# A change to a kernel

A Trainium2 kernel in raw Bass. Each change is traced through the code before it is run; then its result is given, and at the end why.

## The inputs

From the reference program:

~~~python
kernel_name = 'mk_vit_tower_cls_d1_tok_img768_r4_f83ebf'
~~~

The reference program's inputs, by name, type and shape:

~~~text
x: float32 [16, 3, 128, 128]
cls_tok: float32 [1, 1, 192]
L0_tok_W: float32 [192, 768]
L0_tok_b: float32 [192]
L0_attn_qkv_w: float32 [192, 576]
L0_attn_qkv_b: float32 [576]
L0_attn_proj_w: float32 [192, 192]
L0_attn_proj_b: float32 [192]
L0_ffn_Wg: float32 [192, 8]
L0_ffn_bg: float32 [8]
L0_ffn_W1: float32 [8, 192, 768]
L0_ffn_b1: float32 [8, 768]
L0_ffn_W2: float32 [8, 768, 192]
L0_ffn_b2: float32 [8, 192]
~~~

## The kernel

This version passes the check below. Parts that the changes do not touch are left out, as marked.

~~~python
import concourse.bass as bass
from concourse import mybir
from contextlib import ExitStack
F32 = mybir.dt.float32
U32 = mybir.dt.uint32
I32 = mybir.dt.int32
BF16 = mybir.dt.bfloat16
ALU = mybir.AluOpType
ACT = mybir.ActivationFunctionType
AX = mybir.AxisListType
B = 16
C_IN, IMG, PATCH = 3, 128, 16
NPATCH = (IMG // PATCH) ** 2
N = NPATCH + 1
D = 192
DH_, DL_ = 128, D - 128
KT = PATCH * PATCH * C_IN // 128
H, DH = 12, 16
HH = H // 2
CH = HH * DH
VA = DH + 1
XW = N + VA
PAIRS = B // 2
ITERS = 6
E, HID = 8, 768
MT = HID // 128
TILES = PAIRS + 1
NTOK = B * N
ROWS = 128
TOPK = 2
SLOTS = 128
ST = (TOPK * NTOK + E * (SLOTS - 1)) // SLOTS
G = TOPK * TILES
# ... lines 34 to 36 left out
EPS = 1e-5
# ... lines 38 to 40 left out
class Area:
    def __init__(self, tensor):
        self.tensor, self.used = tensor, 0
    def take(self, n):
        self.used += n
        return self.tensor[:, self.used - n:self.used]
    def again(self):
        self.used = 0
def build(nc, xp, cls_tok, tok_w, tok_b, qkv_w, qk_b, v_b, proj_w, proj_b, wg, bg, w1, b1, w2, b2, out):
    ctx = ExitStack()
    with ctx:
        def sb(name, shape, dt=F32):
            return ctx.enter_context(nc.sbuf_tensor(name, shape, dt))
        def sem(name):
            return ctx.enter_context(nc.semaphore(name))
        tokw = sb("tokw", [128, KT, D])
        tokb = sb("tokb", [128, D])
# ... lines 58 to 65 left out
        wg_h = sb("wg_h", [DH_, E])
        wg_l = sb("wg_l", [DL_, E])
        bgb = sb("bgb", [128, E])
        ident = sb("ident", [128, 128])
        ones = sb("ones", [1, N])
        mask = sb("mask", [CH, HH])
        hid = sb("hid", [128, TILES, D])
# ... lines 73 to 80 stand in the diff
        xT_l = sb("xT_l", [DL_, 2, N])
        qT = [front.take(4 * N).rearrange("p (f m n) -> p f m n", f=2, m=2) for s in range(2)]
        kT = [front.take(4 * N)[0:CH].rearrange("p (f m n) -> p f m n", f=2, m=2) for s in range(2)]
        spare = sb("spare", [128, 4 * HH * N])
        kbd = [t.rearrange("p (f m h n) -> p f m h n", f=2, m=2, h=HH) for t in (front.take(4 * HH * N), spare[:, :])]
# ... lines 86 to 91 left out
        wall = sb("wall", [ROWS, B * H, VA])
        csum = sb("csum", [N, B * H])
        mx2 = sb("mx2", [N, 2])
        grow = sb("grow", [1, 4])
# ... lines 96 to 101 stand in the diff
        V = [spare[0:N, HH * N * c:HH * N * (c + 1)].rearrange("p (h n) -> p h n", n=N) for c in range(4)]
        Fin = [area.take(HH * N).rearrange("p (h n) -> p h n", n=N) for c in range(4)]
        den = sb("den", [N, 2, H])
        rden = sb("rden", [N, 2, H])
        ctxv = sb("ctxv", [N, 2, D])
        cT_h = sb("cT_h", [DH_, 2, NPATCH])
# ... lines 108 to 119 stand in the diff
        ysum = area.take(D)
        yout = [area.take(D) for p in range(2)]
# ... lines 122 to 129 stand in the diff
        topf = sb("topf", [128, TILES, TOPK])
        gk = sb("gk", [128, 4, TILES])
        chosen = sb("chosen", [128, TOPK, TILES, E])
# ... lines 133 to 167 left out
        token_of = sb("token_of", [128, 2, TOPK, TILES], BF16)
        npad_row = sb("npad_row", [128, 1])
        tri_e = sb("tri_e", [128, E, E])
        before = sb("before", [128, 128])
        before_b = sb("before_b", [128, 128], BF16)
        ones_b = sb("ones_b", [128, 128], BF16)
        w1h = big[:, 0:E * HID].rearrange("p (e n) -> p e n", e=E)
        w1l = big[0:DL_ + 1, E * HID:2 * E * HID].rearrange("p (e n) -> p e n", e=E)
        w2a = sb("w2a", [128, E, MT * D])
        x2_rows = nc.dram_tensor("x2_rows", (NTOK, D), F32).ap()
        sums = nc.dram_tensor("sums", (NTOK + SLOTS, D), F32).ap()
        sx = [ctx.enter_context(nc.psum_tensor(f"sx{m}", [128, 2, 512], F32)) for m in range(2)]
        bank = [ctx.enter_context(nc.psum_tensor(f"bank{b}", [128, 512], F32)) for b in range(4)]
        half_heads = [sx[m][0:N, :, 0:HH * N].rearrange("p b (h n) -> p b h n", n=N) for m in range(2)]
        gram = [sx[m][0:N, :, 0:HH * XW].rearrange("p b (h n) -> p b h n", n=XW) for m in range(2)]
        HP, HTP = sx
        XP, YP = bank[0], bank[1:3]
        P = [sx[c // 2][0:N, c % 2, 0:HH * N] for c in range(4)]
# ... lines 186 to 196 stand in the diff
            sem(n) for n in ("emb_done", "emb_free", "stat_ok", "mv_ok"))
        eps_ok, sqrt_ok, rstd_ok = (sem(n) for n in ("eps_ok", "sqrt_ok", "rstd_ok"))
        xncls_ok, clsT_done, clsT_ok, xn_ok, xnT_done, xT_ok = (
            sem(n) for n in ("xncls_ok", "clsT_done", "clsT_ok", "xn_ok", "xnT_done", "xT_ok"))
        qk_done, v_done, q_ok, k_ok, kbd_ok, vx_ok = (
            sem(n) for n in ("qk_done", "v_done", "q_ok", "k_ok", "kbd_ok", "vx_ok"))
# ... lines 203 to 209 left out
        t_ok, p1_done, qs_ok, sm_ok, v_ok, p2_done, fin_ok = (
            sems(n, 4) for n in ("t_ok", "p1_done", "qs_ok", "sm_ok", "v_ok", "p2_done", "fin_ok"))
        hb_ok, wv_done, den_ok, rden_ok, ctx_ok, ctxT_done, cT_ok, proj_done, h2_ok, stat2_ok, mv2_ok = (
            sem(n) for n in ("hb_ok", "wv_done", "den_ok", "rden_ok", "ctx_ok", "ctxT_done", "cT_ok", "proj_done",
                             "h2_ok", "stat2_ok", "mv2_ok"))
        eps2_ok, sqrt2_ok, rstd2_ok, x2_ok, x2T_done, x2T_ok = (
            sem(n) for n in ("eps2_ok", "sqrt2_ok", "rstd2_ok", "x2_ok", "x2T_done", "x2T_ok"))
        logit_done, logit_ok, top_ok, topi_ok, topf_ok, gdiff_ok, gexp_ok = (
            sem(n) for n in ("logit_done", "logit_ok", "top_ok", "topi_ok", "topf_ok", "gdiff_ok", "gexp_ok"))
        token_ok, inp_idx_ok, b2_in, ysum_ok, gsplit_ok, found_ok = (
            sem(n) for n in ("token_ok", "inp_idx_ok", "b2_in", "ysum_ok", "gsplit_ok", "found_ok"))
        chosen_ok, count_ok, total_done, rank_done = (
            sem(n) for n in ("chosen_ok", "count_ok", "total_done",
                             "rank_done"))
        sge_ok, in_j_ok, slot_p_ok, in_p_ok, val_ok = (
# ... lines 225 to 240 stand in the diff
            return [(dram[(2 * t + m) * N + 1:(2 * t + m + 1) * N, :], slice(m * NPATCH, (m + 1) * NPATCH))
                    for m in range(2)]
# ... lines 243 to 272 stand in the diff
        @block.gpsimd
        def _(pool):
            pool.memset(ident[:, :], 0.0).then_inc(ident_zero, 1)
            pool.memset(mask[:, :], 1.0).then_inc(mask_one, 1)
            pool.memset(tri_e[:, :, :], 1.0).then_inc(tri_ok, 1)
            pool.memset(before[:, :], 1.0).then_inc(before_ok, 1)
# ... lines 279 to 281 left out
            for m in range(2):
                pool.wait_ge(eidx_ok, 5 + m)
                pool.iota(i_img[m * NPATCH:(m + 1) * NPATCH, 0:PAIRS], pattern=[[2, PAIRS]], base=m,
                          channel_multiplier=0).then_inc(eidx_ok, 1)
            pool.wait_ge(eidx_ok, 7)
            pool.iota(i_img[:, PAIRS:TILES], pattern=[[0, 1]], base=0, channel_multiplier=1).then_inc(eidx_ok, 1)
            for m in range(2):
                pool.wait_ge(eidx_ok, 8 + m)
                pool.iota(i_tok[m * NPATCH:(m + 1) * NPATCH], pattern=[[0, 1]], base=1,
# ... lines 291 to 298 stand in the diff
            pool.wait_ge(mask_one, 1)
            pool.affine_select(out=mask[:, :], in_=mask[:, :], compare_op=ALU.is_ge, fill=0.0, base=0,
                               pattern=[[-DH, HH]], channel_multiplier=1).then_inc(mask_half, 1)
# ... lines 302 to 306 left out
                               pattern=[[1, E], [-1, E]], channel_multiplier=0).then_inc(tri_ok, 1)
            pool.wait_ge(before_ok, 1)
            pool.affine_select(out=before[:, :], in_=before[:, :], compare_op=ALU.is_ge, fill=0.0, base=-1,
# ... lines 310 to 315 stand in the diff
                    pool.tensor_tensor(
                        kbd[s][0:CH, f], kT[s][:, f].unsqueeze(2).broadcast_to([CH, 2, HH, N]),
                        mask[:, :].unsqueeze(1).unsqueeze(3).broadcast_to([CH, 2, HH, N]), ALU.mult,
# ... lines 319 to 335 left out
            def gather(j):
                if j >= XINS:
                    pool.wait_ge(xe_done, j - XINS + 1)
                pool.indirect_dma_start(out=xin[j % XINS], out_offset=None, in_=x2_rows,
# ... lines 340 to 349 stand in the diff
                    pool.wait_ge(add_out, 16 * j)
                pool.indirect_dma_start(out=sums, out_offset=bass.IndirectOffsetOnAxis(ap=idx_add[:, j:j + 1], axis=0),
                                        in_=yout[j % 2], in_offset=None, compute_op=ALU.add).then_inc(add_out, 16)
# ... lines 353 to 355 left out
        def _(act):
            for dst, src in ((tokb[:, :], tok_b.partition_broadcast(128)),
                             (wqkv_h[:, :], qkv_w[0:DH_, :]), (wqkv_l[:, :], qkv_w[DH_:D, :]),
                             (qkb[:, :], qk_b), (vb[:, :], v_b.partition_broadcast(128)),
                             (wp_h[:, :], proj_w[0:DH_, :]), (wp_l[:, :], proj_w[DH_:D, :]),
                             (pb[:, :], proj_b.partition_broadcast(128)),
                             (wg_h[:, :], wg[0:DH_, :]), (wg_l[:, :], wg[DH_:D, :]),
# ... lines 363 to 370 stand in the diff
            act.wait_ge(clsT_done, 1)
            for k, (dst, rows) in enumerate(((xT_h, DH_), (xT_l, DL_))):
                act.copy(dst[:, :, NPATCH], bank[0][0:rows, k * 16:k * 16 + 2]).then_inc(clsT_ok, 1)
# ... lines 374 to 405 left out
            def attention(i, s, first, more):
                if more:
                    transposed_x(i + 1)
                if not first:
                    transpose_out(i - 1, 1)
                exponential(i, 0)
                if more:
                    qk_out(i + 1, 1 - s)
                if not first:
                    gram_out(i - 1, 1)
                transpose_out(i, 0)
                gram_out(i, 0)
# ... lines 418 to 423 stand in the diff
                attention(2 * ii + 2, 0, False, True)
            attention(PAIRS - 1, 1, False, False)
            transpose_out(PAIRS - 1, 1)
            gram_out(PAIRS - 1, 1)
            def square_out(g):
                for c in range(4):
                    act.wait_ge(p1_done[c], g + 1)
                    act.mul(Qs[c][0:N, :, :].rearrange("p h n -> p (h n)"), P[c], BETA).then_inc(qs_ok[c], 1)
            def context_out(j):
                act.wait_ge(ctxT_done, j + 1)
                for k, (dst, dstc, rows) in enumerate(((cT_h, cTc_h, DH_), (cT_l, cTc_l, DL_))):
                    settled(act)
# ... lines 436 to 456 stand in the diff
                act.wait_ge(xe_done, j + 1)
                if not isinstance(j, int) or j:
                    act.wait_ge(l1_done, j)
                act.copy(xe_h, XP[:, 0:SLOTS]).then_inc(xe_ok, 1)
                act.copy(xe_l[0:DL_], XP[0:DL_, SLOTS:2 * SLOTS]).then_inc(xe_ok, 1)
# ... lines 462 to 473 left out
            hidden_out(ST - 1)
        @block.vector
        def _(dve):
            dve.memset(ones[:, :], 1.0).then_inc(ones_ok, 1)
            dve.memset(mv[:, :, :], 1.0).then_inc(mv_init, 1)
# ... lines 479 to 508 stand in the diff
                    rows = 128 if t < PAIRS else B
                    dve.bn_aggr(dst[0:rows, t, :], stats[0:rows, t, :]).then_inc(mv_sem, 1)
                dve.wait_ge(mv_sem, TILES)
            with dve.Fori(0, PAIRS // 2) as it:
# ... lines 513 to 526 left out
            dve.tensor_scalar(xncls[:, :], hid[0:B, PAIRS, :], mv[0:B, PAIRS, 0:1], rstd[0:B, PAIRS:TILES],
                              ALU.subtract, ALU.mult).then_inc(xncls_ok, 1)
            def normalise(i):
                if not isinstance(i, int) or i:
                    dve.wait_ge(xnT_done, i)
                dve.tensor_scalar(xn[:, :], hid[:, i, :], mv[:, i, 0:1], rstd[:, i:i + 1] if isinstance(i, int) else
# ... lines 533 to 538 stand in the diff
                                  AX.X, ALU.max).then_inc(rmax_ok, 1)
                dve.wait_ge(rmax_ok, 2 * i + m + 1)
# ... lines 541 to 552 left out
            def column_sums(i, m):
                dve.wait_ge(xtv_ok, 2 * i + m + 1)
                settled(dve)
                dve.tensor_reduce(csum[:, bass.ds((2 * i + m) * H, H)], xtv[m][0:N, :, 0:N],
                                  AX.X, ALU.add).then_inc(csum_ok, 1)
            def attention(i, first, norm):
                maximum(i, 0)
                values(i, 0)
                if not first:
# ... lines 562 to 571 stand in the diff
            attention(PAIRS - 2, False, False)
            attention(PAIRS - 1, False, False)
            column_sums(PAIRS - 1, 1)
            dve.wait_ge(csum_ok, B)
# ... lines 576 to 593 left out
            def start(j, c):
                dve.tensor_scalar(T[c][0:N, :, :], gall[:, bass.ds((4 * j + c) * HH, HH), :], cscale[:, 0:1], None,
                                  ALU.mult).then_inc(t_ok[c], 1)
            def middle(g, c):
                dve.wait_ge(qs_ok[c], g + 1)
                dve.scalar_tensor_tensor(Sm[c][0:N, :, :].rearrange("p h n -> p (h n)"),
                                         T[c][0:N, :, :].rearrange("p h n -> p (h n)"), 28.0 * KAPPA, P[c],
                                         ALU.mult, ALU.add).then_inc(sm_ok[c], 1)
            def close(g, c, dst, done):
                dve.wait_ge(p2_done[c], g + 1)
                dve.wait_ge(v_ok[c], g + 1)
                dve.scalar_tensor_tensor(dst[c][0:N, :, :].rearrange("p h n -> p (h n)"),
                                         V[c][:, :, :].rearrange("p h n -> p (h n)"), CV, P[c],
                                         ALU.mult, ALU.add).then_inc(done[c], 1)
            def context(j):
                dve.wait_ge(wv_done, j + 1)
                prod = bank[0][0:N, 0:2 * H * VA].rearrange("p (g v) -> p g v", v=VA)
                dve.tensor_scalar(den[:, :, :].rearrange("p m h -> p (m h)"), prod[:, :, VA - 1],
                                  -0.25 / KAPPA, 1e-8, ALU.mult, ALU.max).then_inc(den_ok, 1)
                dve.wait_ge(den_ok, j + 1)
                dve.reciprocal(rden[:, :, :], den[:, :, :]).then_inc(rden_ok, 1)
                dve.wait_ge(rden_ok, j + 1)
                dve.scalar_tensor_tensor(
# ... lines 617 to 653 stand in the diff
            with dve.Fori(1, PAIRS - 1) as j:
# ... lines 655 to 683 stand in the diff
            dve.tensor_copy(topf[:, :, :], topi[:, :, 0:TOPK]).then_inc(topf_ok, 1)
            dve.wait_ge(topf_ok, 1)
            dve.wait_ge(gexp_ok, 1)
            dve.tensor_scalar(gk[:, 0, :], gk[:, 1, :], 1.0, None, ALU.add).then_inc(gate_step, 1)
# ... lines 688 to 802 left out
        def _(pe):
            def two(dst, st_h, st_l, mv_h, mv_l):
# ... lines 805 to 818 stand in the diff
            pe.transpose(bank[0][:, 0:B], xncls[:, 0:DH_], ident[0:B, 0:B])
            pe.transpose(bank[0][0:DL_, B:2 * B], xncls[:, DH_:D], ident[0:B, 0:B]).then_inc(clsT_done, 1)
            pe.wait_ge(clsT_ok, 2)
            def transpose_x(i):
                pe.wait_ge(xn_ok, i + 1)
                if not isinstance(i, int) or i:
                    pe.wait_ge(xT_ok, 2 * i)
                    pe.wait_ge(k_ok, 2 * i)
                pe.transpose(bank[0][:, 0:128], xn[:, 0:DH_], ident[:, :])
                pe.transpose(bank[0][0:DL_, 128:256], xn[:, DH_:D], ident[:, :]).then_inc(xnT_done, 1)
# ... lines 829 to 843 left out
            def scores(i, s, m):
# ... lines 845 to 850 left out
                for f in range(2):
                    last = pe.matmul(sx[m][0:N, f, 0:HH * N], qT[s][:, f, m, :],
                                     kbd[s][:, f, m, :, :].rearrange("p h n -> p (h n)"), start=True, stop=True)
                last.then_inc(score_done, 1)
            def transposes(i, m):
                pe.wait_ge(exp_ok, 2 * i + m + 1)
                for h in range(H):
                    last = pe.transpose(sx[m][0:N, h // HH, N * (h % HH):N * (h % HH) + N], xexp[m][:, h, :],
                                        ident[0:N, 0:N])
                last.then_inc(xt_done, 1)
            def products(i, m):
                pe.wait_ge(xtv_ok, 2 * i + m + 1)
                pe.wait_ge(vx_ok, 2 * i + m + 1)
                for h in range(H):
# ... lines 865 to 874 stand in the diff
                    project_qk(i + 1)
                if not first:
                    products(i - 1, 1)
                transposes(i, 0)
                if more:
                    project_v(i + 1, 0)
                scores(i, s, 1)
# ... lines 882 to 897 stand in the diff
            pe.wait_ge(ones_ok, 1)
            for a in range(2):
                last = pe.transpose(bank[2][0:1, a * N:a * N + N], mx2[:, a:a + 1], ident[0:N, 0:N])
            last.then_inc(gmaxT_done, 1)
            pe.wait_ge(gscale_ok, 1)
            pe.matmul(bank[2][0:N, 256:257], ones[:, :], grow2[0:1, 1:2], start=True, stop=True).then_inc(gbc_done, 1)
            def square(g, c):
                pe.wait_ge(t_ok[c], g + 1)
                for h in range(HH):
                    last = pe.matmul(P[c][:, N * h:N * h + N], T[c][:, h, :], T[c][:, h, :], start=True, stop=True)
                last.then_inc(p1_done[c], 1)
            def product(g, c):
                pe.wait_ge(qs_ok[c], g + 1)
                pe.wait_ge(sm_ok[c], g + 1)
                for h in range(HH):
                    last = pe.matmul(P[c][:, N * h:N * h + N], Qs[c][:, h, :], Sm[c][:, h, :], start=True, stop=True)
                last.then_inc(p2_done[c], 1)
            def apply(j):
                for c in range(4):
                    pe.wait_ge(fin_ok[c], j + 1)
                    for h in range(HH):
                        n = HH * c + h
                        last = pe.matmul(bank[0][0:N, VA * n:VA * n + VA], Fin[c][:, h, :],
                                         wall[:, bass.ds(2 * H * j + n, 1), :].rearrange("p a v -> p (a v)"),
                                         start=True, stop=True)
                last.then_inc(wv_done, 1)
            def transpose_context(j):
                pe.wait_ge(ctx_ok, j + 1)
                for m in range(2):
                    pe.transpose(bank[1][:, N * m:N * m + N], ctxv[:, m, 0:DH_], ident[0:N, 0:N])
                    last = pe.transpose(bank[1][0:DL_, 130 + N * m:130 + N * m + N], ctxv[:, m, DH_:D],
                                        ident[0:N, 0:N])
                last.then_inc(ctxT_done, 1)
            def project_context(j):
# ... lines 932 to 982 stand in the diff
            rank = bank[1][:, 0:G * E].rearrange("p (g e) -> p g e", e=E)
            pe.matmul(rank, before_b[:, :], chosen_b[:, :, :], start=True, stop=False)
            for g in range(G - 1):
                last = pe.matmul(rank[:, g + 1:G, :], ones_b[:, :],
# ... lines 987 to 989 left out
            def by_slot(dst, values):
                for g in range(G):
                    rows = 128 if g % TILES < PAIRS else B
                    last = pe.matmul(dst, in_p[0:rows, g, :], values[0:rows, g, :], start=(g == 0), stop=(g == G - 1))
# ... lines 994 to 1085 left out
~~~

## The check

Each version is built for the chip and then run in the instruction-level simulator with its race detector on. The run must end, and the outputs must be finite and agree with the reference within bounds. A version can fail by a data race, a semaphore race, a deadlock, NaN or inf, wrong values, a read of memory that it has not written, or a refusal by the build. The simulator fills memory that was never written with NaN and refuses most reads of bytes that still belong to an earlier tile.

## Change 1, to the kernel above

~~~diff
--- before.py
+++ after.py
@@ -73,8 +73,7 @@
         mv = sb("mv", [128, TILES, 2])
         rstd = sb("rstd", [128, TILES])
         stat = sb("stat", [128, TILES, 6])
-        front = Area(sb("front", [128, 2 * (KT * 128 + 2 * H * N + H * XW) + 4 * HH * N + 16 * N]))
-        patch = [front.take(KT * 128).rearrange("p (k n) -> p k n", k=KT) for s in range(2)]
+        front = Area(sb("front", [128, 2 * (2 * H * N + H * XW) + 4 * HH * N + 16 * N]))
         xn = sb("xn", [128, D])
         xncls = sb("xncls", [B, D])
         xT_h = sb("xT_h", [DH_, 2, N])
@@ -96,6 +95,8 @@
         grow2 = sb("grow2", [1, 2])
         cscale = sb("cscale", [N, 1])
         area = Area(sb("area", [ROWS, 16 * HH * N]))
+        patch = [area.take(KT * 128).rearrange("p (k n) -> p k n", k=KT) for t in range(PAIRS)]
+        area.again()
         T = [area.take(HH * N).rearrange("p (h n) -> p h n", n=N) for c in range(4)]
         Qs = [area.take(HH * N).rearrange("p (h n) -> p h n", n=N) for c in range(4)]
         Sm = [area.take(HH * N).rearrange("p (h n) -> p h n", n=N) for c in range(4)]
@@ -108,12 +109,12 @@
         cT_l = sb("cT_l", [DL_, 2, NPATCH])
         cTc_h = sb("cTc_h", [DH_, B])
         cTc_l = sb("cTc_l", [DL_, B])
-        mv2 = sb("mv2", [128, TILES, 2])
-        rstd2 = sb("rstd2", [128, TILES])
-        stat2 = sb("stat2", [128, TILES, 6])
+        stat2 = sb("stat2", [128, 2, 6])
+        mv2 = sb("mv2", [128, 2, 2])
+        std2 = sb("std2", [128, 2])
+        rstd2 = sb("rstd2", [128, 2])
         area.again()
         front.again()
-        x2 = area.take(TILES * D).rearrange("p (t d) -> p t d", d=D)
         hs = area.take(HID)
         hT = area.take(HID).rearrange("p (m n) -> p m n", m=MT)
         xin = [area.take(D) for p in range(XINS)]
@@ -122,8 +123,9 @@
         xe_h = area.take(SLOTS)
         xe_l = area.take(SLOTS)[0:DL_ + 1]
         b2t = front.take(E * D).rearrange("p (e d) -> p e d", e=E)
-        x2T_h = front.take(NTOK)
-        x2T_l = front.take(NTOK)[0:DL_]
+        x2 = [front.take(D) for k in range(2)]
+        x2T_h = front.take(128)
+        x2T_l = front.take(128)[0:DL_]
         logit = sb("logit", [128, TILES, E])
         top = sb("top", [128, TILES, 8])
         topi = sb("topi", [128, TILES, 8], U32)
@@ -186,11 +188,11 @@
         def sems(prefix, n):
             return [sem(f"{prefix}{k}") for k in range(n)]
         w_in, consts_in = sem("w_in"), sem("consts_in")
-        patch_in, cls_in = sems("patch_in", 2), sem("cls_in")
+        patch_in, cls_in = sems("patch_in", PAIRS), sem("cls_in")
         ident_zero, ident_ok, mask_one, mask_half, mask_ok, eidx_ok, tri_ok, before_ok = (
             sem(n) for n in ("ident_zero", "ident_ok", "mask_one", "mask_half", "mask_ok", "eidx_ok", "tri_ok",
                              "before_ok"))
-        zero_ok, tiles_zero = sem("zero_ok"), sem("tiles_zero")
+        zero_ok, rows_zero, tiles_zero = sem("zero_ok"), sem("rows_zero"), sem("tiles_zero")
         ones_ok, mv_init, qbs_ok, logit_zero = (
             sem(n) for n in ("ones_ok", "mv_init", "qbs_ok", "logit_zero"))
         emb_done, emb_free, stat_ok, mv_ok = (
@@ -225,16 +227,18 @@
             sem(n) for n in ("sge_ok", "in_j_ok", "slot_p_ok", "in_p_ok", "val_ok"))
         inv_done, pad_ok, idx_ok, gslot_ok, tcmp_ok, texp_ok, texpi_ok, xones_ok = (
             sem(n) for n in ("inv_done", "pad_ok", "idx_ok", "gslot_ok", "tcmp_ok", "texp_ok", "texpi_ok", "xones_ok"))
-        w2_in, w1_in, x2_out, sums_init, add_out, out_done = (
-            sem(n) for n in ("w2_in", "w1_in", "x2_out", "sums_init", "add_out", "out_done"))
+        w2_in, w1_in, rows_out, add_out, out_done = (
+            sem(n) for n in ("w2_in", "w1_in", "rows_out", "add_out", "out_done"))
         get_in = sems("get_in", XINS)
         scale_step, place_step, gate_step = (sem(n) for n in ("scale_step", "place_step", "gate_step"))
         xe_done, xe_ok, l1_done, h_ok, hT_done, hT_ok, l2_done, y_ok = (
             sem(n) for n in ("xe_done", "xe_ok", "l1_done", "h_ok", "hT_done", "hT_ok", "l2_done", "y_ok"))
         block = ctx.enter_context(nc.Block())
         CONSTS = 11 * 16
-        def settled(eng):
-            eng.wait_ge(consts_in, CONSTS)
+        def settled(eng, fact=0):
+            eng.wait_ge(*((consts_in, CONSTS), (w_in, 16), (cls_in, 16))[fact])
+        def rows_before(t):
+            return 16 + 64 * t
         def by_row(dram, t):
             if t == PAIRS:
                 return [(dram[0:NTOK, :].rearrange("(i n) d -> i n d", n=N)[:, 0, :], slice(0, B))]
@@ -243,30 +247,34 @@
         @block.sync
         def _(sp):
             sp.dma_start(tokw[:, :, :], tok_w).then_inc(w_in, 16)
-            sp.dma_start(patch[0][:, :, :], xp[0]).then_inc(patch_in[0], 16)
-            sp.dma_start(patch[1][:, :, :], xp[1]).then_inc(patch_in[1], 16)
+            for t in range(PAIRS):
+                sp.dma_start(patch[t][:, :, :], xp[t]).then_inc(patch_in[t], 16)
             sp.dma_start(hid[0:B, PAIRS, :], cls_tok[0, 0:1, :].partition_broadcast(B)).then_inc(cls_in, 16)
-            with sp.Fori(1, PAIRS // 2) as it:
-                for p in range(2):
-                    sp.wait_ge(emb_done, 2 * it + p - 1)
-                    sp.dma_start(patch[p][:, :, :], xp[2 * it + p]).then_inc(patch_in[p], 16)
+            sp.wait_ge(emb_done, PAIRS)
             sp.dma_start(w2a[:, :, :], w2).then_inc(w2_in, 16)
+            sp.wait_ge(consts_in, CONSTS)
+            sp.dma_start(sums[NTOK:NTOK + SLOTS, :], tokb[:, :]).then_inc(rows_out, 16)
             for c in range(4):
-                sp.wait_ge(t_ok[c], ITERS * (PAIRS - 1) + 1)
-            sp.dma_start(w1h, w1[:, 0:DH_, :].rearrange("e p n -> p e n")).then_inc(w1_in, 16)
-            sp.dma_start(w1l[0:DL_], w1[:, DH_:D, :].rearrange("e p n -> p e n")).then_inc(w1_in, 16)
-            sp.dma_start(w1l[DL_:DL_ + 1], b1.rearrange("e n -> (e n)").unsqueeze(0).rearrange(
-                "a (e n) -> a e n", e=E)).then_inc(w1_in, 16)
+                sp.wait_ge(t_ok[c], 1)
             sp.dma_start(b2t, b2.rearrange("e d -> (e d)").partition_broadcast(128).rearrange(
                 "p (e d) -> p e d", e=E)).then_inc(b2_in, 16)
-            for t in range(TILES):
+            def token_rows(t):
                 sp.wait_ge(x2_ok, t + 1)
                 for rows, part in by_row(x2_rows, t):
-                    sp.dma_start(rows, x2[part, t, :]).then_inc(x2_out, 16)
-            for t in range(TILES):
+                    sp.dma_start(rows, x2[t // PAIRS][part, :]).then_inc(rows_out, 16)
                 for rows, part in by_row(sums, t):
-                    sp.dma_start(rows, hid[part, t, :]).then_inc(sums_init, 16)
-            sp.dma_start(sums[NTOK:NTOK + SLOTS, :], hid[:, 0, :]).then_inc(sums_init, 16)
+                    sp.dma_start(rows, hid[part, t, :]).then_inc(rows_out, 16)
+            for t in range(PAIRS - 1):
+                token_rows(t)
+                if t == PAIRS - 3:
+                    for c in range(4):
+                        sp.wait_ge(t_ok[c], ITERS * (PAIRS - 1) + 1)
+                    sp.dma_start(w1h, w1[:, 0:DH_, :].rearrange("e p n -> p e n")).then_inc(w1_in, 16)
+                    sp.dma_start(w1l[0:DL_], w1[:, DH_:D, :].rearrange("e p n -> p e n")).then_inc(w1_in, 16)
+                    sp.dma_start(w1l[DL_:DL_ + 1], b1.rearrange("e n -> (e n)").unsqueeze(0).rearrange(
+                        "a (e n) -> a e n", e=E)).then_inc(w1_in, 16)
+            for t in (PAIRS - 1, PAIRS):
+                token_rows(t)
             sp.wait_ge(add_out, 16 * ST)
             sp.dma_start(out.rearrange("b n d -> (b n) d"), sums[0:NTOK, :]).then_inc(out_done, 16)
             sp.wait_ge(out_done, 16)
@@ -291,8 +299,6 @@
                           channel_multiplier=1).then_inc(eidx_ok, 1)
             pool.wait_ge(eidx_ok, 10)
             pool.iota(i_pad, pattern=[[0, 1]], base=NTOK, channel_multiplier=1).then_inc(eidx_ok, 1)
-            for tile in T + Qs + Sm + Fin:
-                pool.memset(tile[:, :, :], 0.0).then_inc(tiles_zero, 1)
             pool.wait_ge(ident_zero, 1)
             pool.affine_select(out=ident[:, :], in_=ident[:, :], compare_op=ALU.not_equal, fill=1.0, base=0,
                                pattern=[[-1, 128]], channel_multiplier=1).then_inc(ident_ok, 1)
@@ -310,6 +316,15 @@
                                pattern=[[1, 128]], channel_multiplier=-1).then_inc(before_ok, 1)
             pool.wait_ge(eidx_ok, 11)
             pool.tensor_copy(iota_f[:, :], iota_i[:, :]).then_inc(eidx_ok, 1)
+            pool.wait_ge(eidx_ok, 12)
+            for s in range(2):
+                pool.memset(qT[s][CH:ROWS], 0.0).then_inc(rows_zero, 1)
+                pool.memset(kbd[s][CH:ROWS], 0.0).then_inc(rows_zero, 1)
+            pool.wait_ge(rows_zero, 4)
+            pool.memset(wall[:, :, :], 0.0).then_inc(rows_zero, 1)
+            pool.wait_ge(emb_done, PAIRS)
+            for tile in T + Qs + Sm + Fin:
+                pool.memset(tile[:, :, :], 0.0).then_inc(tiles_zero, 1)
             def spread_k(i, s):
                 pool.wait_ge(k_ok, 2 * i + 2)
                 for f in range(2):
@@ -340,10 +355,9 @@
                                         in_offset=bass.IndirectOffsetOnAxis(ap=idx_get[:, j:j + 1], axis=0),
                                         ).then_inc(get_in[j % XINS], 16)
             pool.wait_ge(idx_ok, 2)
-            pool.wait_ge(x2_out, 16 * (2 * PAIRS + 1))
+            pool.wait_ge(rows_out, rows_before(PAIRS) + 32)
             for j in range(XINS):
                 gather(j)
-            pool.wait_ge(sums_init, 16 * (2 * PAIRS + 2))
             for j in range(ST):
                 pool.wait_ge(y_ok, j + 1)
                 if j:
@@ -363,8 +377,6 @@
                              (bgb[:, :], bg.partition_broadcast(128))):
                 act.dma_start(dst, src).then_inc(consts_in, 16)
             act.wait_ge(consts_in, CONSTS)
-            act.wait_ge(zero_ok, 7)
-            act.wait_ge(tiles_zero, 16)
             act.mul(qbs[:, :], qkb[:, 0:2], DH ** -0.5).then_inc(qbs_ok, 1)
             act.wait_ge(eps_ok, 1)
             act.activation(rstd[:, :], rstd[:, :], ACT.Sqrt).then_inc(sqrt_ok, 1)
@@ -418,6 +430,8 @@
                 exponential(i, 1)
             transposed_x(0)
             qk_out(0, 0)
+            act.wait_ge(rows_zero, 5)
+            act.wait_ge(zero_ok, 2)
             attention(0, 0, True, True)
             with act.Fori(0, PAIRS // 2 - 1) as ii:
                 attention(2 * ii + 1, 1, False, True)
@@ -436,21 +450,31 @@
                     src = bank[1][0:rows, 130 * k:130 * k + 130].rearrange("p (m n) -> p m n", m=2)
                     act.copy(dst[:, :, :], src[:, :, 0:NPATCH]).then_inc(cT_ok, 1)
                     act.copy(dstc[:, bass.ds(2 * j, 2)], src[:, :, NPATCH]).then_inc(cT_ok, 1)
+            act.wait_ge(tiles_zero, 16)
             with act.Fori(0, ITERS) as g:
                 square_out(g)
-            with act.Fori(1, PAIRS) as j:
-                with act.Fori(0, ITERS) as it:
-                    square_out(ITERS * j + it)
-                context_out(j - 1)
-            context_out(PAIRS - 1)
-            act.wait_ge(eps2_ok, 1)
-            act.activation(rstd2[:, :], rstd2[:, :], ACT.Sqrt).then_inc(sqrt2_ok, 1)
-            for t in range(TILES):
-                rows = 128 if t < PAIRS else B
+            def deviation(t, k):
+                act.wait_ge(eps2_ok, t + 1)
+                settled(act)
+                act.activation(std2[:, k:k + 1], std2[:, k:k + 1], ACT.Sqrt).then_inc(sqrt2_ok, 1)
+            def transposed_x2(t, rows):
                 act.wait_ge(x2T_done, t + 1)
                 for k, (dst, r) in enumerate(((x2T_h, DH_), (x2T_l, DL_))):
-                    act.copy(dst[:, 128 * t:128 * t + rows],
-                             bank[t % 2][0:r, 128 * k:128 * k + rows]).then_inc(x2T_ok, 1)
+                    act.copy(dst[:, 0:rows], bank[3][0:r, 128 * k:128 * k + rows]).then_inc(x2T_ok, 1)
+            with act.Fori(1, PAIRS) as j:
+                for it in range(ITERS):
+                    square_out(ITERS * j + it)
+                    if it == 1:
+                        context_out(j - 1)
+                    if it == 3:
+                        deviation(j - 1, 0)
+                    if it == 4:
+                        transposed_x2(j - 1, 128)
+            context_out(PAIRS - 1)
+            deviation(PAIRS - 1, 0)
+            deviation(PAIRS, 1)
+            transposed_x2(PAIRS - 1, 128)
+            transposed_x2(PAIRS, B)
             act.wait_ge(gdiff_ok, 1)
             act.activation(gk[:, 1, :], gk[:, 0, :], ACT.Exp).then_inc(gexp_ok, 1)
             def tokens_out(j):
@@ -479,30 +503,14 @@
             dve.memset(mv2[:, :, :], 1.0).then_inc(mv_init, 1)
             dve.memset(chosen[:, :, :, :], 0.0).then_inc(mv_init, 1)
             dve.memset(ones_b[:, :], 1.0).then_inc(mv_init, 1)
-            dve.wait_ge(before_ok, 2)
-            dve.tensor_copy(before_b[:, :], before[:, :]).then_inc(mv_init, 1)
-            dve.wait_ge(eidx_ok, 12)
-            for r in range(TOPK):
-                dve.tensor_copy(token_of[:, 0, r, :], timg).then_inc(token_ok, 1)
-            dve.memset(token_of[:, 1, :, PAIRS:TILES], 0.0).then_inc(token_ok, 1)
-            dve.tensor_copy(token_of[:, 1, :, 0:PAIRS], ttok.unsqueeze(2).broadcast_to([128, TOPK, PAIRS]),
-                            ).then_inc(token_ok, 1)
-            dve.wait_ge(token_ok, 4)
-            dve.tensor_scalar(npad_row[:, :], pad_row, -1.0, None, ALU.mult).then_inc(pad_ok, 1)
             dve.memset(logit[:, :, :], 0.0).then_inc(logit_zero, 1)
             for m in range(2):
                 dve.memset(xtv[m][:, :, :], 0.0).then_inc(emb_free, 1)
-            for s in range(2):
-                dve.memset(qT[s][CH:ROWS], 0.0).then_inc(zero_ok, 1)
-                dve.memset(kbd[s][CH:ROWS], 0.0).then_inc(zero_ok, 1)
-            dve.memset(wall[:, :, :], 0.0).then_inc(zero_ok, 1)
             dve.wait_ge(emb_free, 2)
             for m in range(2):
                 dve.memset(xtv[m][0:N, :, XW - 1:XW], 1.0).then_inc(zero_ok, 1)
             dve.wait_ge(consts_in, CONSTS)
-            dve.wait_ge(mv_init, 5)
-            dve.wait_ge(tiles_zero, 16)
-            dve.wait_ge(zero_ok, 7)
+            dve.wait_ge(mv_init, 4)
             def mean_variance(stats, dst, stats_sem, mv_sem):
                 dve.wait_ge(stats_sem, TILES)
                 for t in range(TILES):
@@ -533,6 +541,16 @@
                                   rstd[:, bass.ds(i, 1)], ALU.subtract, ALU.mult).then_inc(xn_ok, 1)
             normalise(0)
             normalise(1)
+            dve.wait_ge(before_ok, 2)
+            dve.tensor_copy(before_b[:, :], before[:, :]).then_inc(before_ok, 1)
+            dve.wait_ge(eidx_ok, 12)
+            for r in range(TOPK):
+                dve.tensor_copy(token_of[:, 0, r, :], timg).then_inc(token_ok, 1)
+            dve.memset(token_of[:, 1, :, PAIRS:TILES], 0.0).then_inc(token_ok, 1)
+            dve.tensor_copy(token_of[:, 1, :, 0:PAIRS], ttok.unsqueeze(2).broadcast_to([128, TOPK, PAIRS]),
+                            ).then_inc(token_ok, 1)
+            dve.wait_ge(token_ok, 4)
+            dve.tensor_scalar(npad_row[:, :], pad_row, -1.0, None, ALU.mult).then_inc(pad_ok, 1)
             def maximum(i, m):
                 dve.wait_ge(score_done, 2 * i + m + 1)
                 dve.tensor_reduce(rmax[:, m, :].rearrange("p (f h) -> p f h", f=2), half_heads[m],
@@ -562,10 +580,11 @@
                     column_sums(i - 1, 1)
                     dve.wait_ge(gram_done, 2 * i)
                 values(i, 1)
+                if norm:
+                    normalise(i + 2)
                 maximum(i, 1)
                 column_sums(i, 0)
-                if norm:
-                    normalise(i + 2)
+            dve.wait_ge(zero_ok, 2)
             attention(0, True, True)
             with dve.Fori(1, PAIRS - 2) as i:
                 attention(i, False, True)
@@ -617,37 +636,60 @@
                     ctxv[:, :, :].rearrange("p m (h d) -> p (m h) d", d=DH), prod[:, :, 0:DH], -0.25 / KAPPA,
                     rden[:, :, :].rearrange("p m h -> p (m h)").unsqueeze(2).broadcast_to([N, 2 * H, DH]),
                     ALU.mult, ALU.mult).then_inc(ctx_ok, 1)
-            def residual(j, rows):
-                dve.wait_ge(proj_done, j + 1)
-                dve.tensor_tensor(hid[0:rows, j, :], bank[2][0:rows, 0:D], hid[0:rows, j, :],
+            def residual(t, k, rows):
+                dve.wait_ge(proj_done, t + 1)
+                dve.tensor_tensor(hid[0:rows, t, :], bank[2][0:rows, 0:D], hid[0:rows, t, :],
                                   ALU.add).then_inc(h2_ok, 1)
-                dve.wait_ge(h2_ok, j + 1)
+                dve.wait_ge(h2_ok, t + 1)
                 settled(dve)
-                dve.bn_stats(stat2[0:rows, j, :], hid[0:rows, j, :]).then_inc(stat2_ok, 1)
+                dve.bn_stats(stat2[0:rows, k, :], hid[0:rows, t, :]).then_inc(stat2_ok, 1)
+            def variance(t, k, rows):
+                dve.wait_ge(stat2_ok, t + 1)
+                settled(dve, 1)
+                dve.bn_aggr(mv2[0:rows, k, :], stat2[0:rows, k, :]).then_inc(mv2_ok, 1)
+                dve.wait_ge(mv2_ok, t + 1)
+                dve.tensor_scalar(std2[0:rows, k:k + 1], mv2[0:rows, k, 1:2], EPS, None, ALU.add).then_inc(eps2_ok, 1)
+            def layer_norm(t, k, rows):
+                dve.wait_ge(sqrt2_ok, t + 1)
+                dve.reciprocal(rstd2[0:rows, k:k + 1], std2[0:rows, k:k + 1]).then_inc(rstd2_ok, 1)
+                dve.wait_ge(rstd2_ok, t + 1)
+                if k == 0:
+                    dve.wait_ge(rows_out, rows_before(t))
+                dve.tensor_scalar(x2[k][0:rows, :], hid[0:rows, t, :], mv2[0:rows, k, 0:1], rstd2[0:rows, k:k + 1],
+                                  ALU.subtract, ALU.mult).then_inc(x2_ok, 1)
+            def logits(t, rows):
+                dve.wait_ge(logit_done, t + 1)
+                dve.tensor_tensor(logit[0:rows, t, :], bank[3][0:rows, 256:256 + E], bgb[0:rows, :],
+                                  ALU.add).then_inc(logit_ok, 1)
             def pair(j, tail, more):
                 g0 = ITERS * j
-                for c in range(4):
-                    middle(g0, c)
-                for c in range(4):
-                    close(g0, c, T, t_ok)
+                def step(g, dst, done, last):
+                    for c in range(4):
+                        middle(g, c)
+                    if last and more:
+                        for c in range(4):
+                            dve.wait_ge(sm_ok[c], g0 + ITERS)
+                            start(j + 1, c)
+                    for c in range(4):
+                        close(g, c, dst, done)
+                if not tail:
+                    with dve.Fori(0, ITERS - 1) as it:
+                        step(g0 + it, T, t_ok, False)
+                else:
+                    for it in range(ITERS - 1):
+                        step(g0 + it, T, t_ok, False)
+                        if it == 0:
+                            context(j - 1)
+                        if it == 2:
+                            residual(j - 1, 0, 128)
+                            variance(j - 1, 0, 128)
+                        if it == 3:
+                            layer_norm(j - 1, 0, 128)
+                step(g0 + ITERS - 1, Fin, fin_ok, True)
                 if tail:
-                    context(j - 1)
-                with dve.Fori(1, ITERS - 1) as it:
-                    for c in range(4):
-                        middle(g0 + it, c)
-                    for c in range(4):
-                        close(g0 + it, c, T, t_ok)
-                for c in range(4):
-                    middle(g0 + ITERS - 1, c)
-                for c in range(4):
-                    if more:
-                        dve.wait_ge(sm_ok[c], g0 + ITERS)
-                        start(j + 1, c)
-                for c in range(4):
-                    close(g0 + ITERS - 1, c, Fin, fin_ok)
-                if tail:
-                    residual(j - 1, 128)
+                    logits(j - 1, 128)
             dve.wait_ge(hb_ok, 2)
+            dve.wait_ge(tiles_zero, 16)
             for c in range(4):
                 start(0, c)
             pair(0, False, True)
@@ -655,29 +697,25 @@
                 pair(j, True, True)
             pair(PAIRS - 1, True, False)
             context(PAIRS - 1)
-            residual(PAIRS - 1, 128)
-            residual(PAIRS, B)
-            mean_variance(stat2, mv2, stat2_ok, mv2_ok)
-            dve.tensor_scalar(rstd2[:, :], mv2[:, :, 1], EPS, None, ALU.add).then_inc(eps2_ok, 1)
-            dve.wait_ge(sqrt2_ok, 1)
-            dve.reciprocal(rstd2[:, :], rstd2[:, :]).then_inc(rstd2_ok, 1)
-            dve.wait_ge(rstd2_ok, 1)
-            for t in range(TILES):
-                rows = 128 if t < PAIRS else B
-                dve.tensor_scalar(x2[0:rows, t, :], hid[0:rows, t, :], mv2[0:rows, t, 0:1],
-                                  rstd2[0:rows, t:t + 1], ALU.subtract, ALU.mult).then_inc(x2_ok, 1)
-            dve.wait_ge(logit_done, 1)
+            def greatest(tiles):
+                for t in tiles:
+                    dve.max(top[:, t, :], logit[:, t, :]).then_inc(top_ok, 1)
+                dve.wait_ge(top_ok, tiles[-1] + 1)
+                for t in tiles:
+                    dve.max_index(topi[:, t, :], top[:, t, :], logit[:, t, :]).then_inc(topi_ok, 1)
             dve.wait_ge(logit_zero, 1)
-            lp = bank[3][:, 0:TILES * E].rearrange("p (t e) -> p t e", e=E)
-            dve.tensor_tensor(logit[:, 0:PAIRS, :], lp[:, 0:PAIRS, :],
-                              bgb[:, :].unsqueeze(1).broadcast_to([128, PAIRS, E]), ALU.add).then_inc(logit_ok, 1)
-            dve.tensor_tensor(logit[0:B, PAIRS, :], lp[0:B, PAIRS, :], bgb[0:B, :], ALU.add).then_inc(logit_ok, 1)
-            dve.wait_ge(logit_ok, 2)
-            for t in range(TILES):
-                dve.max(top[:, t, :], logit[:, t, :]).then_inc(top_ok, 1)
-            dve.wait_ge(top_ok, TILES)
-            for t in range(TILES):
-                dve.max_index(topi[:, t, :], top[:, t, :], logit[:, t, :]).then_inc(topi_ok, 1)
+            dve.wait_ge(logit_ok, PAIRS - 1)
+            greatest(range(PAIRS - 1))
+            residual(PAIRS - 1, 0, 128)
+            residual(PAIRS, 1, B)
+            variance(PAIRS - 1, 0, 128)
+            variance(PAIRS, 1, B)
+            layer_norm(PAIRS - 1, 0, 128)
+            layer_norm(PAIRS, 1, B)
+            logits(PAIRS - 1, 128)
+            logits(PAIRS, B)
+            dve.wait_ge(logit_ok, TILES)
+            greatest(range(PAIRS - 1, TILES))
             dve.tensor_tensor(gk[:, 0, :], top[:, :, 1], top[:, :, 0], ALU.subtract).then_inc(gdiff_ok, 1)
             dve.memset(xe_l[DL_:DL_ + 1], 1.0).then_inc(xones_ok, 1)
             dve.wait_ge(topi_ok, TILES)
@@ -805,14 +843,13 @@
                 pe.matmul(dst, st_h, mv_h, start=True, stop=False)
                 return pe.matmul(dst, st_l, mv_l, start=False, stop=True)
             pe.wait_ge(w_in, 16)
-            with pe.Fori(0, PAIRS // 2) as it:
-                for p in range(2):
-                    pe.wait_ge(patch_in[p], 16 * it + 16)
-                    pe.wait_ge(emb_free, 2 * it + p + 1)
-                    for k in range(KT):
-                        last = pe.matmul(bank[p][:, 0:D], patch[p][:, k, :], tokw[:, k, :],
-                                         start=(k == 0), stop=(k == KT - 1))
-                    last.then_inc(emb_done, 1)
+            for t in range(PAIRS):
+                pe.wait_ge(patch_in[t], 16)
+                pe.wait_ge(emb_free, t + 1)
+                for k in range(KT):
+                    last = pe.matmul(bank[t % 2][:, 0:D], patch[t][:, k, :], tokw[:, k, :],
+                                     start=(k == 0), stop=(k == KT - 1))
+                last.then_inc(emb_done, 1)
             pe.wait_ge(ident_ok, 1)
             pe.wait_ge(consts_in, CONSTS)
             pe.wait_ge(xncls_ok, 1)
@@ -865,10 +902,8 @@
                     last = pe.matmul(sx[m][0:N, h // HH, XW * (h % HH):XW * (h % HH) + XW],
                                      xtv[m][:, h, 0:N], xtv[m][:, h, :], start=True, stop=True)
                 last.then_inc(gram_done, 1)
-            def attention(i, s, first, more):
+            def attention(i, s, first, more, more2):
                 scores(i, s, 0)
-                if more:
-                    transpose_x(i + 1)
                 if not first:
                     transposes(i - 1, 1)
                 if more:
@@ -882,16 +917,22 @@
                 products(i, 0)
                 if more:
                     project_v(i + 1, 1)
+                if more2:
+                    transpose_x(i + 2)
             transpose_x(0)
             project_qk(0)
             project_v(0, 0)
             project_v(0, 1)
-            pe.wait_ge(zero_ok, 7)
-            attention(0, 0, True, True)
-            with pe.Fori(0, PAIRS // 2 - 1) as ii:
-                attention(2 * ii + 1, 1, False, True)
-                attention(2 * ii + 2, 0, False, True)
-            attention(PAIRS - 1, 1, False, False)
+            transpose_x(1)
+            pe.wait_ge(rows_zero, 5)
+            pe.wait_ge(zero_ok, 2)
+            attention(0, 0, True, True, True)
+            with pe.Fori(0, PAIRS // 2 - 2) as ii:
+                attention(2 * ii + 1, 1, False, True, True)
+                attention(2 * ii + 2, 0, False, True, True)
+            attention(PAIRS - 3, 1, False, True, True)
+            attention(PAIRS - 2, 0, False, True, False)
+            attention(PAIRS - 1, 1, False, False, False)
             transposes(PAIRS - 1, 1)
             products(PAIRS - 1, 1)
             pe.wait_ge(gmax_ok, 2)
@@ -932,51 +973,49 @@
                 pe.wait_ge(cT_ok, 4 * j + 4)
                 two(bank[2][:, 0:D], cT_h[:, :, :].rearrange("p m n -> p (m n)"),
                     cT_l[:, :, :].rearrange("p m n -> p (m n)"), wp_h[:, :], wp_l[:, :]).then_inc(proj_done, 1)
-            def pair(j, tail):
-                g0 = ITERS * j
+            def transpose_x2(t, k, rows):
+                pe.wait_ge(x2_ok, t + 1)
+                pe.transpose(bank[3][:, 0:rows], x2[k][0:rows, 0:DH_], ident[0:rows, 0:rows])
+                pe.transpose(bank[3][0:DL_, 128:128 + rows], x2[k][0:rows, DH_:D],
+                             ident[0:rows, 0:rows]).then_inc(x2T_done, 1)
+            def router(t, rows):
+                pe.wait_ge(x2T_ok, 2 * t + 2)
+                two(bank[3][0:rows, 256:256 + E], x2T_h[:, 0:rows], x2T_l[:, 0:rows],
+                    wg_h[:, :], wg_l[:, :]).then_inc(logit_done, 1)
+            pe.wait_ge(tiles_zero, 16)
+            with pe.Fori(0, ITERS) as g:
                 for c in range(4):
-                    if tail:
-                        pe.wait_ge(fin_ok[c], j)
-                    square(g0, c)
-                if tail:
-                    apply(j - 1)
+                    square(g, c)
                 for c in range(4):
-                    product(g0, c)
-                with pe.Fori(1, ITERS - 1) as it:
+                    product(g, c)
+            with pe.Fori(1, PAIRS) as j:
+                for it in range(ITERS):
                     for c in range(4):
-                        square(g0 + it, c)
+                        if it == 0:
+                            pe.wait_ge(fin_ok[c], j)
+                        square(ITERS * j + it, c)
+                    if it == 0:
+                        apply(j - 1)
+                    if it == 1:
+                        transpose_context(j - 1)
+                    if it == 2:
+                        project_context(j - 1)
+                    if it == 4:
+                        transpose_x2(j - 1, 0, 128)
+                    if it == 5:
+                        router(j - 1, 128)
                     for c in range(4):
-                        product(g0 + it, c)
-                for c in range(4):
-                    square(g0 + ITERS - 1, c)
-                if tail:
-                    transpose_context(j - 1)
-                for c in range(4):
-                    product(g0 + ITERS - 1, c)
-                if tail:
-                    project_context(j - 1)
-            pair(0, False)
-            with pe.Fori(1, PAIRS) as j:
-                pair(j, True)
+                        product(ITERS * j + it, c)
             apply(PAIRS - 1)
             transpose_context(PAIRS - 1)
             project_context(PAIRS - 1)
             pe.wait_ge(h2_ok, PAIRS)
             two(bank[2][0:B, 0:D], cTc_h[:, :], cTc_l[:, :], wp_h[:, :], wp_l[:, :]).then_inc(proj_done, 1)
-            for t in range(TILES):
-                rows = 128 if t < PAIRS else B
-                pe.wait_ge(x2_ok, t + 1)
-                if t >= 2:
-                    pe.wait_ge(x2T_ok, 2 * (t - 1))
-                pe.transpose(bank[t % 2][:, 0:rows], x2[0:rows, t, 0:DH_], ident[0:rows, 0:rows])
-                pe.transpose(bank[t % 2][0:DL_, 128:128 + rows], x2[0:rows, t, DH_:D],
-                             ident[0:rows, 0:rows]).then_inc(x2T_done, 1)
-            for t in range(TILES):
-                cols = slice(128 * t, 128 * t + (128 if t < PAIRS else B))
-                pe.wait_ge(x2T_ok, 2 * t + 2)
-                last = two(bank[3][0:cols.stop - cols.start, E * t:E * t + E], x2T_h[:, cols], x2T_l[:, cols],
-                           wg_h[:, :], wg_l[:, :])
-            last.then_inc(logit_done, 1)
+            transpose_x2(PAIRS - 1, 0, 128)
+            router(PAIRS - 1, 128)
+            pe.wait_ge(logit_ok, PAIRS)
+            transpose_x2(PAIRS, 1, B)
+            router(PAIRS, B)
             pe.wait_ge(count_ok, 1)
             pe.matmul(bank[2][:, 0:E], ones_b[:, :], count_b[:, :], start=True, stop=True).then_inc(total_done, 1)
             pe.wait_ge(chosen_ok, 2 * TOPK + 1)
~~~

### Trace

1. The diff in order:
- `front` loses the patch buffers. Eight `patch` slots go into `area`, followed by `area.again()`.
- `stat2`, `mv2` and `rstd2` shrink to two slots, and a new `std2` [128, 2] appears. `x2` (two slots) and a one-tile `x2T_h`/`x2T_l` move into `front`.
- Semaphores: `patch_in` becomes 8, `rows_zero` is added, and `rows_out` replaces `x2_out` and `sums_init`. `settled` gains `fact`, and `rows_before` is new.
- SP: eight patch loads, a pad store from `tokb`, an early `b2t`, and `token_rows`.
- Pool: zeroes the `qT`/`kbd` tails and `wall`; area tiles are zeroed after `emb_done`; gather waits on `rows_out`.
- ACT: later waits; `deviation` and `transposed_x2` inside the pair loop.
- DVE: setup reordered; norm and logits per tile; `greatest` split in two.
- PE: embedding unrolled, `transpose_x` moved earlier, router per tile in `bank[3]`.

2. Space and patch lifetime. The patches take 8·6·128 = 6144 columns, and `area` has 16·6·65 = 6240, so they fit. Could Pool zero a tile over a patch still being read? `pool.wait_ge(emb_done, PAIRS)` needs 8, one from each tile's last matmul, and PE matmuls complete in order. Each PE tile waits for its own `patch_in[t]` at 16. DVE, ACT and PE all wait `tiles_zero` 16 before using T, Qs or Sm. This closes.

3. Embedding credits. PE waits `emb_free` at t+1. The two `xtv` memsets give 1 and 2, so t=0 and t=1 pass, and t=2 needs the first release of bank 0. These are the old numbers, unrolled. Closed by `pe.wait_ge(emb_free, t + 1)`.

4. Moved zeroing. `rows_zero` reaches 4 from the two `qT` and two `kbd` tails, then 5 from `wall`. ACT's `qk_out(0, 0)` runs before its wait; does it collide? Pool writes partitions 96:128 and the projection fills the 96 head rows. PE waits for 5 before scores, and `zero_ok` now gets two increments, with waits of 2. `mv_init` gets mv, mv2, chosen and ones_b, which is 4, matching the wait. Waits in left-out lines cannot be read.

5. Aliases in `front`. `b2t` covers columns 0..1536, `x2` 1536..1920 and `x2T` 1920..2176, all over qT, kT and `kbd[0]` (which ends at 2600). SP loads `b2t` after `t_ok[c]` 1. `start(0, c)` follows DVE's `score_done` waits up to 16, so the last scores have read them. `x2` is first written in pair 1. No overlap in time remains.

6. Counting `rows_out`. The pad store gives 16, and each full tile gives four DMAs, 64. For t=0 `rows_before` is 16; for t=3, 208; for t=7, 464. Could a later DMA satisfy an earlier wait? `token_rows(t)` waits `x2_ok` t+1, which DVE raises only after waiting `rows_before(t)`, so nothing later is in flight and the wait is for the full total. Pool waits 16+512+32 = 560, the whole total. SP's pause after t=5 wants `t_ok` 43, which is `start(7, c)` in pair 6; DVE's `layer_norm(6)` then needs 400, already issued. No cycle forms there.

7. Pair loop order, j=1. PE it=0 does apply, then DVE context; PE it=1 transposes, and ACT it=1 copies; PE it=2 projects. DVE after step 2 adds the residual and raises `eps2_ok`; ACT it=3 does the square root; DVE after step 3 writes `x2`. PE it=4 transposes, ACT it=4 copies after its `square_out`, PE it=5 routes, DVE adds logits at the end. Each engine's needed square or product increment precedes the wait it blocks on. j=7 repeats this, with `more` false only removing `start`.

8. `bank[3]`. The transpose takes columns 0:256 and the router 256:264. Router waits `x2T_ok` 2t+2, so ACT has finished reading. The next transpose waits `x2_ok`, which DVE raises after `logits` of the previous tile. For the last tile PE has `pe.wait_ge(logit_ok, PAIRS)`. `x2T_h` is overwritten only after `x2T_done`, behind the prior router on PE. No PSUM conflict appears.

9. New name `std2`: who writes each byte before its first read? The only writer besides the in-place square root is `dve.tensor_scalar(std2[0:rows, k:k + 1], mv2[0:rows, k, 1:2], EPS, ...)`. The reader is `act.activation(std2[:, k:k + 1], std2[:, k:k + 1], ACT.Sqrt)`, over all 128 partitions.
- For t=0..7, k=0 and rows=128, so the whole column is written.
- For t=8, `variance(PAIRS, 1, B)` has rows=16 and k=1, so only partitions 0:16 of column 1 are written. `deviation(PAIRS, 1)` then reads partitions 0:128 of column 1.
Is column 1 filled earlier in rows 16:128? `std2` is a new name with its own `sb` allocation; the diff adds no memset for it, and unchanged left-out lines cannot name it. `dve.memset(mv2[:, :, :], 1.0)` covers `mv2` only. Before the change the add ran over `rstd2[:, :]` from the fully initialised `mv2`, so the whole square root input was written. Now 112 partitions are read unwritten.

10. Does that matter to values? `layer_norm(PAIRS, 1, B)` uses rows 0:16 only, so the output would not carry the NaN. The read itself still occurs, on every schedule, and the memory is filled with NaN.

11. Other places. Logit rows 16:128 of tile 8 are zeroed by the initial memset, so `dve.max` reads written data. `greatest` waits `top_ok` 7 and then 9, and `topi_ok` ends at 9. `stat2` is read only over `rows`. Pool's gather reads `x2_rows` after 560. These close.

12. Forecast: counts, aliases and ordering hold, and the one certain fault is the full-height square root on column 1 of `std2`, of which only 16 partitions have been written. It should be met at the tail, as a read of unwritten memory; the same read could be reported as NaN on the way, which ranks second.

Verdict before the run: it reads memory that it has not written, or goes out of bounds (chance of passing: 7 in 100).

### Result

The version read memory that it had not written, or went out of bounds.

~~~text
RuntimeError: Attempt to read data for sbuf tensor std2 (id: 50) accessed memory that's partially uninitialized
~~~

## Trying a fix

Step 9 already found this fault: the message's partially uninitialized `std2` is column 1, of which `variance(PAIRS, 1, B)` writes 16 partitions while the square root in `deviation(PAIRS, 1)` reads 128. A repair must bound that read and write to the written rows.

~~~diff
--- before.py
+++ after.py
@@ -454,8 +454,8 @@
             with act.Fori(0, ITERS) as g:
                 square_out(g)
-            def deviation(t, k):
+            def deviation(t, k, rows=128):
                 act.wait_ge(eps2_ok, t + 1)
                 settled(act)
-                act.activation(std2[:, k:k + 1], std2[:, k:k + 1], ACT.Sqrt).then_inc(sqrt2_ok, 1)
+                act.activation(std2[0:rows, k:k + 1], std2[0:rows, k:k + 1], ACT.Sqrt).then_inc(sqrt2_ok, 1)
             def transposed_x2(t, rows):
                 act.wait_ge(x2T_done, t + 1)
@@ -473,5 +473,5 @@
             context_out(PAIRS - 1)
             deviation(PAIRS - 1, 0)
-            deviation(PAIRS, 1)
+            deviation(PAIRS, 1, B)
             transposed_x2(PAIRS - 1, 128)
             transposed_x2(PAIRS, B)
~~~

The square root for the class tile now touches partitions 0:16 of column 1, exactly those that `variance` writes and the reciprocal reads. The other eight calls keep all 128 rows, and no count or space total changes. The remaining risk is a fault in the tail that this stop hid, such as in the last transposes, the router or the reused space in `area`; the printed waits there close, so a pass is likely. Chance of passing: 87 in 100.

The patched version passed the check.

The pass confirms the cause: with the root bounded to `B` rows for the last tile, no unwritten byte of `std2` is read, though the patched version was not run on a chip. It cures the fault, adds no wait and gives up no overlap or part of the change. A start-up memset of `std2` would also define those bytes, at the price of roots that nobody uses, so bounding the read was not the only possible repair, as the "must" before the patch has it.

## Why change 1 failed

The rule comes from the check's own statement: a version can fail by a read of memory that it has not written, and here it did although the value is not used later. Before change 1 the root ran in place in `rstd2[:, :]`, filled by an add over `mv2[:, :, 1]` in all 128 partitions, which `dve.memset(mv2[:, :, :], 1.0)` had initialised. On a chip the spare rows would hold arbitrary values, but ACTIVATE works element by element and those results are unused.

The trace in hindsight. The forecast was right. Step 9 decided it, and step 10 rightly kept the values out of it.

Step 1 is false in saying that `x2T_h` and `x2T_l` move into `front`: they were already taken from it and only shrink to one tile, so only `x2` moves. It is harmless, since step 5 uses the right columns.

Step 6 is false in saying DVE raises `x2_ok` "only after waiting `rows_before(t)`": `if k == 0:` skips that for tile 8. It is harmless, since Pool waits for the whole 560.

Step 7 is false in "`more` false only removing `start`": the four `sm_ok` waits go too, harmlessly.

Steps 3 and 4 rested partly on left-out `emb_free` increments and `qk_out`. The failing run reported the `std2` read alone; the patched version then ran to the end, tail included, and the check found no second fault.

To carry over. When a full-width temporary is replaced by a new per-tile buffer, compare the partitions each read covers with those its writer covers for the short last tile, and either bound the read to those rows or see that the remaining rows of the new buffer are written first, by a memset or by a full-height operation on written data.
